# A change to a kernel

A Trainium2 kernel in raw Bass for eight cores. Each change is traced through the code before it is run; then its result is given, and at the end why.

## The inputs

From the reference program:

~~~python
kernel_name = 'mk_recurrent_d1_jaxref_2048_cb9241'
def setup_inputs(seed: int = 0):
    np.random.seed(seed)
    _w = jnp.asarray
    def _L0_attn_setup():
        import jax, jax.numpy as jnp
        import numpy as np
        B, L, DM, H, N = (4, 4096, 2048, 32, 128)
        HD = DM // H
        key = jax.random.key(seed)
        ks = jax.random.split(key, 6)
        x = jax.random.normal(ks[0], (B, L, DM), dtype=jnp.float32)
        Wx = jax.random.normal(ks[1], (DM, 2 * N + H), dtype=jnp.float32) * 0.02
        Wg = jax.random.normal(ks[2], (DM, DM), dtype=jnp.float32) * 0.02
        bg = jnp.zeros((DM,), dtype=jnp.float32)
        Wo = jax.random.normal(ks[3], (DM, DM), dtype=jnp.float32) * 0.02
        A = -1.0 + 0.1 * jax.random.normal(ks[4], (H, N), dtype=jnp.float32)
        Dp = jnp.ones((H,), dtype=jnp.float32)
        return {'x': x, 'Wx': Wx, 'Wg': Wg, 'bg': bg, 'Wo': Wo, 'A': A, 'Dp': Dp}
    _L0_attn_in = _L0_attn_setup()
    def _L0_ffn_setup():
        import jax, jax.numpy as jnp
        import numpy as np
        DIM = 2048
        INNER = 8192
        EPS_RMS = 1e-06
        EPS_Q = 1e-05
        def simple_rms_norm(x, dim):
            rms = jnp.sqrt(jnp.mean(x * x, axis=-1, keepdims=True) + EPS_RMS)
            return x / rms * dim ** (-0.5)
        def activation_quant(x):
            scale = 127.0 / jnp.clip(jnp.max(jnp.abs(x), axis=-1, keepdims=True), EPS_Q)
            return jnp.clip(jnp.round(x * scale), -128, 127) / scale
        def weight_quant(w):
            return jnp.sign(w) * jnp.mean(jnp.abs(w))
        def bit_linear(x, w, b, dim_in):
            x_norm = simple_rms_norm(x, dim_in)
            x_q = activation_quant(x_norm)
            w_q = weight_quant(w)
            return jnp.einsum('bsd,od->bso', x_q, w_q) + b
        key = jax.random.key(seed)
        k1, k2, k3, k4, k5 = jax.random.split(key, 5)
        bound1 = 1.0 / np.sqrt(DIM)
        bound2 = 1.0 / np.sqrt(INNER)
        return {'x': jax.random.normal(k1, (4, 2048, DIM), dtype=jnp.float32), 'w1': jax.random.uniform(k2, (INNER, DIM), jnp.float32, -bound1, bound1), 'b1': jax.random.uniform(k3, (INNER,), jnp.float32, -bound1, bound1), 'w2': jax.random.uniform(k4, (DIM, INNER), jnp.float32, -bound2, bound2), 'b2': jax.random.uniform(k5, (DIM,), jnp.float32, -bound2, bound2)}
    _L0_ffn_in = _L0_ffn_setup()
    _d = {
        "L0_attn_x": _L0_attn_in["x"],
        "L0_attn_Wx": _L0_attn_in["Wx"],
        "L0_attn_Wg": _L0_attn_in["Wg"],
        "L0_attn_bg": _L0_attn_in["bg"],
        "L0_attn_Wo": _L0_attn_in["Wo"],
        "L0_attn_A": _L0_attn_in["A"],
        "L0_attn_Dp": _L0_attn_in["Dp"],
        "L0_ffn_w1": _L0_ffn_in["w1"],
        "L0_ffn_b1": _L0_ffn_in["b1"],
        "L0_ffn_w2": _L0_ffn_in["w2"],
        "L0_ffn_b2": _L0_ffn_in["b2"],
    }
    _x0 = _d["L0_attn_x"]
    _d["L0_attn_x"] = jax.random.normal(jax.random.fold_in(jax.random.key(seed), 1), (4, 2048, 2048), dtype=_x0.dtype)
    del _x0
    return _d
~~~

## The kernel

This version passes the check below. Parts that the changes do not touch are left out, as marked.

~~~python
import numpy as np
import ml_dtypes
from contextlib import ExitStack
import concourse.bass as bass
import concourse.mybir as mybir
from concourse.bass_utils import run_bass_kernel_spmd
F32 = mybir.dt.float32
BF16 = mybir.dt.bfloat16
I32 = mybir.dt.int32
AF = mybir.ActivationFunctionType
ALU = mybir.AluOpType
AX = mybir.AxisListType
B_, T, D = 4, 2048, 2048
H, N, HD = 32, 128, 64
INNER = 8192
TOWN = 1024
NCORES = 8
SQD = float(np.sqrt(D))
MAGIC = 12582912.0
def build_program():
    nc = bass.Bass("TRN2", target_bir_lowering=False)
    def dram(name, shape, dt, kind="ExternalInput"):
        return nc.dram_tensor(name, shape, dt, kind=kind).ap()
# ... lines 24 to 33 left out
    w2_hbm = dram("w2blk", [64, 128, 2048], F32)
# ... lines 35 to 39 left out
    out_hbm = dram("out", [TOWN, D], F32, "ExternalOutput")
# ... lines 41 to 43 left out
    al2_hbm = dram("al2sc", [1, 128], F32, "Internal")
    EARLY = [[], [(0, 0), (0, 1)], [(0, 2)], [(0, 3), (1, 0)], [(0, 4), (1, 1), (1, 2)],
             [(0, 5), (1, 3), (1, 4)], [(0, 6), (1, 5), (1, 6)], [(0, 7), (1, 7)]]
    GROUPS = [g for tile in EARLY for g in tile] + [(ib, t) for ib in range(2, 16) for t in range(8)]
    BLOCK_END = [max(n for n, g in enumerate(GROUPS) if g[0] == ib) + 1 for ib in range(16)]
    def early_groups(L):
        first = sum(len(g) for g in EARLY[:L])
        return range(first, first + len(EARLY[L]))
    def other_tile(n):
        return 8 + (n - 16) // 2 if 16 <= n < 32 and n % 2 == 0 else None
    def proj_step(n):
        return n - 33 if 33 <= n < 37 else None
    def unit_of(n):
        return n - 38 if 38 <= n < 38 + 64 else None
    def gate_of(n):
        return n - 107 if 107 <= n < 123 else None
    ORDER2 = []
# ... lines 61 to 64 left out
    SIGNS2 = [sum(s for _, s, _ in ORDER2[:i + 1]) for i in range(len(ORDER2))]
    SUMS2 = [sum(a for _, _, a in ORDER2[:i + 1]) for i in range(len(ORDER2))]
    PLACE2 = {q: i for i, (q, sign, _) in enumerate(ORDER2) if sign}
    LAST_SUM = max(i for i in range(len(ORDER2)) if ORDER2[i][2])
    def sums_upto(q):
        return [i for i in range(PLACE2[q] + 1) if ORDER2[i][2]]
    def f2_tile_end(db, t):
        return 8 * (16 * db + 15) + t + 1 if db < 3 else 8 * 60 + 4 * (t + 1)
    with ExitStack() as ctx:
        base = nc.sbuf_base
        base = (base + 31) // 32 * 32
        def sb(name, at, cols, dt):
            return nc.alloc_sbuf_tensor_at(name, [128, cols], dt, offset=base + at)
        KB = 1024
# ... lines 79 to 87 left out
        alphas = sb("alphas", 1760, 96, F32)
        aw1 = sb("aw1", 2176, 128, F32)
# ... lines 90 to 107 left out
        Cfm = sb("Cfm", 174 * KB, TOWN, F32)
# ... lines 109 to 111 left out
        d_t = [sb(f"d{i}", (134 + 4 * i) * KB, TOWN, F32) for i in range(6)]
# ... lines 113 to 117 left out
        yfB = sb("yfB", 158 * KB, 16 * TOWN, BF16)
# ... lines 119 to 121 left out
        sev = [sb("sev0", 138 * KB, 512, F32), sb("sev1", 140 * KB, 512, F32), sb("sev2", 4 * KB, 512, F32)]
# ... lines 123 to 126 left out
        w2f = [sb(f"w2f{i}", (70 + 8 * i) * KB, 2048, F32) for i in range(3)]
        sg2 = [sb(f"sg2_{i}", (94 + 4 * i) * KB, 2048, BF16) for i in range(6)]
        b2B = sb("b2B_t", 118 * KB, D, F32)
        al2B = sb("al2B", 3584, 128, F32)
        zb8 = [sb(f"zb{i}", (126 + 2 * i) * KB, 512, F32) for i in range(8)]
        zb = zb8[:4]
# ... lines 133 to 136 left out
        pm = ctx.enter_context(nc.psum_tensor("pm", [128, 4096], F32))
        pmb = pm.bitcast(BF16)
        def S(name):
            return ctx.enter_context(nc.semaphore(name))
# ... lines 141 to 154 left out
        eB_set, e_set, hi_set, lo_set, C_set = S("eB_set"), S("e_set"), S("hi_set"), S("lo_set"), S("C_set")
        pu_done, dm_done, ln_done, ex_done, dd_done = S("pu_done"), S("dm_done"), S("ln_done"), S("ex_done"), S("dd_done")
        sc_done, yp_done, py_done = S("sc_done"), S("yp_done"), S("py_done")
# ... lines 158 to 165 left out
        wo_in = [S(f"wo_in{i}") for i in range(2)]
        wo_done, sev_done = S("wo_done"), S("sev_done")
        s_out = [S(f"s_out{i}") for i in range(3)]
        w2_in = [S(f"w2_in{i}") for i in range(3)]
        sgn2, abs2, f2_done = S("sgn2"), S("abs2"), S("f2_done")
        ev2_dve, ev2_act = S("ev2_dve"), S("ev2_act")
        S2_out = [S(f"S2_out{i}") for i in range(8)]
        al2_v, al2_out, al2_in = S("al2_dve"), S("al2_out"), S("al2_in")
        b2_in = S("b2_in")
        z_in = [S(f"z_in{i}") for i in range(4)]
# ... lines 176 to 178 left out
        fz_done, si_done, ms_done, ax_done = S("fz_done"), S("si_done"), S("ms_done"), S("ax_done")
        o_out = [S(f"o_out{i}") for i in range(4)]
        block = ctx.enter_context(nc.Block())
        def bank(b):
            return pm[:, b * 512:(b + 1) * 512]
        def bank_bf(b):
            return pmb[:, b * 1024:(b + 1) * 1024]
        def s_place(v):
            return sin[v % 2] if v < 24 else sin8[v - 24]
        def x_place(v):
            return xin[v % 2] if v < 24 else xin8[v - 24] if v < 28 else (sin + xin)[v - 28]
        def s_ready(v):
            return (s_in[v % 2], 16 * (v // 2 + 1)) if v < 24 else (s8_in[v - 24], 16)
        def x_ready(v):
            return (xf_in[v % 2], 16 * (v // 2 + 1)) if v < 24 else (x8_in[v - 24], 16)
        def wo_of(t):
            return range((0, 10, 18, 25, 32)[min(t, 4)], (10, 18, 25, 32, 32)[min(t, 4)])
        def by_chunks(dst, i, half):
            return dst.rearrange("p (k t) -> p k t", k=16)[:, 8 * half:8 * half + 8, i * 128:(i + 1) * 128]
        def src_bank(b):
            return bank_bf(b).rearrange("p (k t) -> p k t", k=8)
        @block.sync
        def _(e):
# ... lines 202 to 225 left out
            e.wait_ge(z_done, 32)
            def final_loads(v):
                db, t = v // 8, v % 8
                if v == 0:
                    for i in range(8):
                        e.wait_ge(S2_out[i], 16 * 3)
                if db < 3:
                    if v >= 4:
                        e.wait_ge(o_out[v % 4], 16 * (v // 4))
                    e.dma_start(out=zb[v % 4][:], in_=S2_hbm[v]).then_inc(z_in[v % 4], 16)
                    if v >= 2:
                        e.wait_ge(ms_done, v - 1)
                elif v == 24:
                    e.wait_ge(sgn2, 64)
                e.dma_start(out=s_place(v)[:], in_=s_hbm[v]).then_inc(s_ready(v)[0], 16)
                if 2 <= v < 24:
                    e.wait_ge(ax_done, v - 1)
                if v == 28:
                    e.wait_ge(ax_done, 24)
                e.dma_start(out=x_place(v)[:],
                            in_=x_hbm[TOWN + t * 128:TOWN + (t + 1) * 128, db * 512:(db + 1) * 512]
                            ).then_inc(x_ready(v)[0], 16)
            vs = list(range(24))
            for i, (q, sign, summed) in enumerate(ORDER2):
                if i >= 3:
                    e.wait_ge(sgn2, SIGNS2[i - 3])
                    e.wait_ge(abs2, SUMS2[i - 3])
                e.dma_start(out=w2f[i % 3][:], in_=w2_hbm[q]).then_inc(w2_in[i % 3], 16)
                if i == 8:
                    e.wait_ge(q2_done, 64)
                    for j in range(3):
                        e.wait_ge(s_out[j], 16 * (11, 11, 10)[j])
                    e.dma_start(out=b2B[:], in_=b2B_hbm).then_inc(b2_in, 16)
                if i == LAST_SUM + 2:
                    e.wait_ge(al2_v, 1)
                    e.dma_start(out=al2_hbm.rearrange("o p -> p o"), in_=alphas[:, 81:82]).then_inc(al2_out, 16)
                    e.wait_ge(al2_out, 16)
                    e.dma_start(out=al2B[:], in_=al2_hbm.broadcast_to([128, 128])).then_inc(al2_in, 16)
                if sign and q >= 53:
                    for v in vs[2 * (q - 53):2 * (q - 53) + 2]:
                        final_loads(v)
            for v in range(22, 32):
                final_loads(v)
            for b in range(4):
                e.wait_ge(o_out[b], 16 * 8)
        @block.scalar
        def _(e):
# ... lines 273 to 275 left out
            def sign1(q):
                ib = q // 4
                if q % 4 == 0 and ib >= 2:
                    e.wait_ge(f1_done, BLOCK_END[ib - 2])
                e.wait_ge(w1_in[q % 3], 16 * (q // 3 + 1))
                e.activation(out=sl[ib % 2][:, (q % 4) * 2048:(q % 4 + 1) * 2048], in_=w1f[q % 3][:],
                             func=AF.Sign).then_inc(sgn1, 1)
            def store1(n):
                ib, t = GROUPS[n]
                e.wait_ge((ev1_dve, ev1_act)[n % 2], n // 2 + 1)
                e.dma_start(out=S1_hbm[t, ib], in_=ev1[n % 4][:]).then_inc(s1_out[n % 4], 16)
            def evict1(n):
                if n % 2:
                    e.wait_ge(f1_done, n + 1)
                    if n >= 4:
                        e.wait_ge(s1_out[n % 4], 16 * (n // 4))
                    e.activation(out=ev1[n % 4][:], in_=bank(n % 4), func=AF.Copy).then_inc(ev1_act, 1)
                    store1(n - 1)
                    store1(n)
            def own_sums(L):
                o = 24 * (L % 2)
                e.wait_ge(x_in[L % 2], 16 * (L // 2 + 1))
                if L >= 2:
                    e.wait_ge(tr_done, 2 * (L - 1))
                    e.wait_ge(nb_done, L - 1)
                e.activation(out=xnb[L % 2][:], in_=xt[L % 2][:], func=AF.Identity,
                             accum_out=ls[:, o:o + 1]).then_inc(ln_a, 1)
                e.wait_ge(ln_a, 2 * L + 1)
                e.activation(out=xnb[L % 2][:], in_=xt[L % 2][:], func=AF.Square,
                             accum_out=ls[:, o + 1:o + 2]).then_inc(ln_a, 1)
            def normed(L):
                o = 24 * (L % 2)
                e.wait_ge(nb_done, L + 1)
                if L >= 8:
                    e.wait_ge(tr_done, 2 * (L - 1))
                else:
                    e.wait_ge(ln_a, 2 * L + 2)
                e.activation(out=xnb[L % 2][:], in_=xt[L % 2][:], func=AF.Identity, scale=ls[:, o + 10:o + 11],
                             bias=ls[:, o + 12:o + 13]).then_inc(xn_done, 1)
            def evict_xn(L):
                e.wait_ge(tr_done, 2 * L + 1)
                e.activation(out=by_chunks(xnT_ow if L < 8 else xnT_ot, L % 8, 0), in_=src_bank(4),
                             func=AF.Copy).then_inc(evx_a, 1)
            own_sums(0)
            for L in range(8):
# ... lines 321 to 330 left out
                for half in range(2):
                    e.wait_ge(trk_done, 2 * L + half + 1)
                    e.activation(out=by_chunks(k1T, L, half), in_=src_bank(6 + half), func=AF.Copy).then_inc(evk, 1)
            for n in early_groups(7):
                evict1(n)
            for j in range(4):
                sign1(8 + j)
            def project(p):
# ... lines 339 to 341 left out
                if p == 0:
                    e.wait_ge(xn_done, 16)
                e.activation(out=eB[:, c0:c0 + 512], in_=bank(6), func=AF.Exp).then_inc(eB_set, 1)
                e.wait_ge(pE_done, p + 1)
                if p >= 1:
                    e.wait_ge(lo_set, p)
                if idx < 2:
                    e.activation(out=etmp[:64], in_=bank(7)[:64], func=AF.Exp, bias=maskc[:64, 0:1]).then_inc(e_set, 1)
                else:
                    e.activation(out=etmp[:64], in_=bank(7)[:64], func=AF.Exp).then_inc(e_set, 1)
            def unit(r):
                h, d, a = r // 2, d_t[r % 6], a_t[r % 3]
                e.wait_ge(dm_done, r + 1)
                e.activation(out=d[:], in_=d[:], func=AF.Ln, bias=1.0).then_inc(ln_done, 1)
                e.wait_ge(ln_done, r + 1)
                if r >= 3:
                    e.wait_ge(sc_done, r - 2)
                e.activation(out=a[:], in_=d[:], func=AF.Exp, scale=At[:, h:h + 1]).then_inc(ex_done, 1)
                e.wait_ge(ex_done, r + 1)
                e.activation(out=d[:], in_=d[:], func=AF.Square).then_inc(dd_done, 1)
            for n in range(16, 128):
                L, p, r, c = other_tile(n), proj_step(n), unit_of(n), gate_of(n)
# ... lines 364 to 375 left out
                if c is not None:
                    e.wait_ge(pg_done, c + 1)
                    if c >= 1:
                        e.wait_ge(yf_done, c)
                    e.activation(out=gt[:], in_=pm[:, 3072:4096], func=AF.Sigmoid, bias=bgc[:, c:c + 1]).then_inc(gt_done, 1)
                if n % 2 == 0 and n // 8 < 15:
                    sign1(4 * (n // 8 + 1) + (n % 8) // 2)
                evict1(n)
            def wo_evict(u):
                e.wait_ge(wo_done, u + 1)
                if u >= 3:
                    e.wait_ge(s_out[u % 3], 16 * (u // 3))
                e.activation(out=sev[u % 3][:], in_=bank(u % 4), func=AF.Copy).then_inc(sev_done, 1)
                e.wait_ge(sev_done, u + 1)
                e.dma_start(out=s_hbm[u], in_=sev[u % 3][:]).then_inc(s_out[u % 3], 16)
            for t in range(8):
                us = list(wo_of(t))
                for c in range(4):
                    n = 4 * t + c
                    rc = row[:, c * 2048:(c + 1) * 2048]
                    e.wait_ge(z_done, n + 1)
                    e.activation(out=rc, in_=rc, func=AF.Gelu).then_inc(ge_done, 1)
                for c in range(4):
                    n = 4 * t + c
# ... lines 400 to 406 left out
                    if c == 0 and t == 1:
                        for i in range(4):
                            e.wait_ge(s1_out[i], 16 * 32)
                    if c == 0 and t == 4:
                        e.wait_ge(wo_done, 32)
                    e.activation(out=k2T[t][:, 0:2048], in_=row[:, c * 2048:(c + 1) * 2048], func=AF.Square,
                                 accum_out=hs[:, c:c + 1]).then_inc(sq2_done, 1)
                    for u in us[3 * c:3 * c + 3]:
                        wo_evict(u)
                if t == 7:
                    for q in range(2):
                        e.wait_ge(w2_in[q], 16)
                        e.activation(out=sg2[q][:], in_=w2f[q][:], func=AF.Sign).then_inc(sgn2, 1)
                for p in range(8):
                    n = 8 * t + p
                    e.wait_ge(tp_done, n + 1)
                    e.activation(out=k2T[t][:, p * 1024:(p + 1) * 1024], in_=bank_bf(4 + n % 2), func=AF.Copy).then_inc(tev_done, 1)
            def store_out(v):
                e.wait_ge(ax_done, v + 1)
                e.dma_start(out=out_hbm[(v % 8) * 128:(v % 8 + 1) * 128, (v // 8) * 512:(v // 8 + 1) * 512],
                            in_=zb[v % 4][:]).then_inc(o_out[v % 4], 16)
            def silu(v):
                e.wait_ge(fz_done, v + 1)
                e.activation(out=zb[v % 4][:], in_=zb[v % 4][:], func=AF.Silu).then_inc(si_done, 1)
            for db in range(4):
                for q in range(16 * db + 5, min(64, 16 * db + 21)) if db else range(2, 21):
                    i = PLACE2[q]
                    e.wait_ge(w2_in[i % 3], 16 * (i // 3 + 1))
                    if q < 6:
                        e.wait_ge(q2_done, 64)
                    else:
                        e.wait_ge(f2_done, 8 * (q - 5))
                    e.activation(out=sg2[q % 6][:], in_=w2f[i % 3][:], func=AF.Sign).then_inc(sgn2, 1)
                    if q >= 54:
                        for v in (2 * (q - 54), 2 * (q - 54) + 1):
                            silu(v)
                            if v >= 2:
                                store_out(v - 2)
                if db < 3:
                    for t in range(1, 8, 2):
                        v = 8 * db + t
# ... lines 448 to 450 left out
                        else:
                            for i in range(2):
                                e.wait_ge(s_out[i], 16 * 11)
                        e.activation(out=zb8[v % 8][:], in_=bank(t), func=AF.Copy).then_inc(ev2_act, 1)
            for v in range(20, 32):
                silu(v)
                store_out(v - 2)
            for v in range(30, 32):
                store_out(v)
        @block.vector
        def _(e):
            ns = 0
            e.memset(onesf[:], 1.0).then_inc(ones_set, 1)
            def abs_sum1(q):
                e.wait_ge(w1_in[q % 3], 16 * (q // 3 + 1))
                e.reduce_sum(out=aw1[:, q:q + 1], in_=w1f[q % 3][:], axis=AX.X, apply_absolute_value=True).then_inc(abs1, 1)
            def evict1(n):
                if n % 2 == 0:
                    e.wait_ge(f1_done, n + 1)
                    if n >= 4:
                        e.wait_ge(s1_out[n % 4], 16 * (n // 4))
                    e.tensor_copy(ev1[n % 4][:], bank(n % 4)).then_inc(ev1_dve, 1)
            def evict_xn(L):
                e.wait_ge(tr_done, 2 * L + 2)
                e.tensor_copy(by_chunks(xnT_ow if L < 8 else xnT_ot, L % 8, 1), src_bank(5)).then_inc(evx_d, 1)
            def extremes(L):
                o = 24 * (L % 2)
                e.wait_ge(x_in[L % 2], 16 * (L // 2 + 1))
                e.reduce_max(out=ls[:, o + 2:o + 3], in_=xt[L % 2][:], axis=AX.X).then_inc(mm_done, 1)
                e.tensor_reduce(out=ls[:, o + 3:o + 4], in_=xt[L % 2][:], axis=AX.X, op=ALU.min).then_inc(mm_done, 1)
            extremes(0)
            for L in range(8):
                o = 24 * (L % 2)
                def c_(i, w=1):
                    return ls[:, o + i:o + i + w]
# ... lines 486 to 560 left out
            def other_bias(L):
                o = 24 * (L % 2)
                e.wait_ge(pw_done, L + 1)
                e.scalar_tensor_tensor(out=ls[:, o + 12:o + 13], in0=ls[:, o + 4:o + 5], scalar=-1.0,
                                       in1=ls[:, o + 10:o + 11], op0=ALU.mult, op1=ALU.mult).then_inc(nb_done, 1)
            def project(p):
                idx = (2, 3, 0, 1)[p]
                c0 = idx * 512
                e.wait_ge(e_set, p + 1)
                e.tensor_copy(ehl[:64, c0:c0 + 512], etmp[:64]).then_inc(hi_set, 1)
                e.wait_ge(hi_set, p + 1)
                e.tensor_sub(ehl[32:64, c0:c0 + 512], etmp[32:64], ehl[32:64, c0:c0 + 512]).then_inc(lo_set, 1)
                if idx >= 2:
                    e.wait_ge(pC_done, p + 1)
                    e.tensor_copy(Cfm[:, p * 512:(p + 1) * 512], bank(6)).then_inc(C_set, 1)
            def product(r):
                if r == 0:
                    e.wait_ge(eB_set, 4)
                    e.wait_ge(pE_done, 4)
                if r >= 6:
                    if r % 2:
                        e.wait_ge(py_done, (r - 5) // 2)
                    else:
                        e.wait_ge(sc_done, r - 4)
                half = r % 2
                e.wait_ge(pu_done, r + 1)
                e.tensor_mul(d_t[r % 6][:], eB[:, half * TOWN:(half + 1) * TOWN], pm[:, 2048:3072]).then_inc(dm_done, 1)
            def scan(r):
                d = d_t[r % 6]
                e.wait_ge(ex_done, r + 1)
                e.wait_ge(dd_done, r + 1)
                if r % 2:
                    e.wait_ge(sc_done, r)
                e.tensor_tensor_scan(out=d[:], data0=a_t[r % 3][:], data1=d[:],
                                     initial=d_t[(r - 1) % 6][:, TOWN - 1:TOWN] if r % 2 else 0.0,
                                     op0=ALU.mult, op1=ALU.add).then_inc(sc_done, 1)
            for n in range(16, 128):
                L, p, r, c = other_tile(n), proj_step(n), unit_of(n), gate_of(n)
                if n == 16:
                    e.wait_ge(const_in, 16 * 6)
# ... lines 601 to 610 left out
                    product(r)
                if 38 + 2 <= n < 38 + 66:
                    scan(n - 40)
                if n == 106:
                    e.wait_ge(py_done, 32)
                    e.tensor_copy(yhl[:64], pm[:64, 3072:4096]).then_inc(yhi_set, 1)
                    e.wait_ge(yhi_set, 1)
                    e.tensor_sub(yhl[32:64], pm[32:64, 3072:4096], yhl[32:64]).then_inc(ylo_set, 1)
                if c is not None:
# ... lines 620 to 625 left out
                    e.wait_ge(gt_done, c + 1)
                    e.tensor_mul(yfB[:, c * TOWN:(c + 1) * TOWN], sf[:], gt[:]).then_inc(yf_done, 1)
                if n % 2 == 0 and n // 8 < 15:
                    abs_sum1(4 * (n // 8 + 1) + (n % 8) // 2)
                evict1(n)
                if n == 120:
                    e.wait_ge(abs1, 64)
                    e.reduce_sum(out=alphas[:, 82:83], in_=aw1[:, 0:64], axis=AX.X).then_inc(al_v, 1)
            e.wait_ge(al_p, 1)
            e.tensor_scalar(out=a1col[:, 0:8], in0=qsm[:, 64:72], scalar1=bank(4)[:, 0:1],
# ... lines 636 to 638 left out
            for t in range(8):
# ... lines 640 to 648 left out
                e.wait_ge(mx_done, 4 * t + 4)
                e.reduce_max(out=hs[:, 8:9], in_=hs[:, 4:8], axis=AX.X).then_inc(hst, 1)
                e.wait_ge(sq2_done, 4 * t + 4)
                e.reduce_sum(out=hs[:, 9:10], in_=hs[:, 0:4], axis=AX.X).then_inc(hst, 1)
                e.wait_ge(hst, 6 * t + 2)
                e.tensor_scalar(out=hs[:, 11:12], in0=hs[:, 9:10], scalar1=1.0, scalar2=1e-6 * INNER,
# ... lines 655 to 676 left out
            for db in range(3):
                for i in sums_upto(16 * db + 20)[done:]:
                    q = ORDER2[i][0]
                    e.wait_ge(w2_in[i % 3], 16 * (i // 3 + 1))
                    e.reduce_sum(out=aw1[:, 64 + q:65 + q], in_=w2f[i % 3][:], axis=AX.X,
                                 apply_absolute_value=True).then_inc(abs2, 1)
                    done += 1
                for t in range(0, 8, 2):
                    v = 8 * db + t
                    e.wait_ge(f2_done, f2_tile_end(db, t))
                    if v >= 8:
                        e.wait_ge(S2_out[v % 8], 16 * (v // 8))
                    else:
                        for i in range(2):
                            e.wait_ge(s_out[i], 16 * 11)
                    e.tensor_copy(zb8[v % 8][:], bank(t)).then_inc(ev2_dve, 1)
            e.wait_ge(abs2, 64)
            e.reduce_sum(out=alphas[:, 81:82], in_=aw1[:, 64:128], axis=AX.X).then_inc(al2_v, 1)
            e.wait_ge(al2_in, 16)
            e.reduce_sum(out=alphas[:, 83:84], in_=al2B[:], axis=AX.X).then_inc(al2_v, 1)
            e.wait_ge(al2_v, 2)
            e.tensor_scalar(out=a1col[:, 16:24], in0=a1col[:, 8:16], scalar1=alphas[:, 83:84],
                            scalar2=1.0 / (127.0 * INNER * D), op0=ALU.mult, op1=ALU.mult).then_inc(al2_v, 1)
            e.wait_ge(al2_v, 3)
            e.wait_ge(b2_in, 16)
            def times_s(v):
                e.wait_ge(si_done, v + 1)
                e.wait_ge(*s_ready(v))
                e.tensor_mul(zb[v % 4][:], zb[v % 4][:], s_place(v)[:]).then_inc(ms_done, 1)
            for v in range(32):
                db, t = v // 8, v % 8
                if db < 3:
                    e.wait_ge(z_in[v % 4], 16 * (v // 4 + 1))
                    src = zb[v % 4][:]
                else:
                    e.wait_ge(f2_done, f2_tile_end(3, t))
                    e.wait_ge(o_out[v % 4], 16 * (v // 4))
                    src = bank(t)
                e.scalar_tensor_tensor(out=zb[v % 4][:], in0=src, scalar=a1col[:, 16 + t:17 + t],
                                       in1=b2B[:, db * 512:(db + 1) * 512], op0=ALU.mult, op1=ALU.add).then_inc(fz_done, 1)
                if v >= 1:
                    times_s(v - 1)
            times_s(31)
        @block.tensor
        def _(e):
            def group1(n):
                ib, t = GROUPS[n]
                if n >= 4:
                    e.wait_ge((ev1_dve, ev1_act)[n % 2], n // 2 - 1)
                if ib < 2:
                    e.wait_ge(evk, 2 * (t + 1))
                for k in range(16):
                    if k % 4 == 0 and (n < 16 or t == 0):
                        e.wait_ge(sgn1, 4 * ib + k // 4 + 1)
                    m = e.matmul(bank(n % 4), k1T[:, k * TOWN + t * 128:k * TOWN + (t + 1) * 128],
                                 sl[ib % 2][:, k * 512:(k + 1) * 512], start=(k == 0), stop=(k == 15))
                m.then_inc(f1_done, 1)
            def turn(L):
                e.wait_ge(xn_done, L + 1)
                for half in range(2):
                    if L >= 1:
                        e.wait_ge((evx_a, evx_d)[half], L)
                    for k in range(8 * half, 8 * half + 8):
                        m = e.transpose(bank_bf(4 + half)[:, (k % 8) * 128:(k % 8 + 1) * 128],
                                        xnb[L % 2][:, k * 128:(k + 1) * 128], eyeb[:])
                    m.then_inc(tr_done, 1)
# ... lines 743 to 755 left out
            def project(p):
# ... lines 757 to 764 left out
                else:
                    e.wait_ge(C_set, min(p, 2))
                    e.wait_ge(eB_set, p)
                    e.wait_ge(e_set, p)
# ... lines 769 to 778 left out
            def spread(r):
                h, half = r // 2, r % 2
                if r == 0:
                    e.wait_ge(lo_set, 4)
                    e.wait_ge(sel_in, 32)
                else:
                    e.wait_ge(dm_done, r)
                for tc in range(2):
                    m = e.matmul(bank(4 + tc), bsel[:64, h * 128:(h + 1) * 128],
                                 ehl[:64, half * TOWN + tc * 512:half * TOWN + (tc + 1) * 512], start=True, stop=True)
                m.then_inc(pu_done, 1)
            def y_sum(h):
                if h == 0:
                    e.wait_ge(eB_set, 4)
                    e.wait_ge(e_set, 4)
                e.wait_ge(yp_done, h + 1)
                for tc in range(2):
                    m = e.matmul(bank(6 + tc)[:64], onehot[:, 31 - h:95 - h],
                                 d_t[(2 * h + 1) % 6][:, tc * 512:(tc + 1) * 512], start=(h == 0), stop=(h == H - 1))
                m.then_inc(py_done, 1)
# ... lines 799 to 817 left out
            for n in range(16, 128):
# ... lines 819 to 830 left out
                if n == 125:
                    e.wait_ge(sf_done, 16)
                    e.wait_ge(al_v, 1)
                    e.wait_ge(ones_set, 1)
                    e.matmul(bank(4)[:, 0:1], onesf[:], alphas[:, 82:83], start=True, stop=True).then_inc(al_p, 1)
            def wo_group(u):
                db, t = u // 8, u % 8
# ... lines 838 to 841 left out
                    e.wait_ge(yf_done, 16)
                if t == 0:
                    e.wait_ge(wo_in[db % 2], 16 * (db // 2 + 1))
                if u >= 4:
                    e.wait_ge(sev_done, u - 3)
                for k in range(16):
                    m = e.matmul(bank(u % 4), yfB[:, k * TOWN + t * 128:k * TOWN + (t + 1) * 128],
                                 WoB[db % 2][:, k * 512:(k + 1) * 512], start=(k == 0), stop=(k == 15))
                m.then_inc(wo_done, 1)
            for t in range(8):
# ... lines 852 to 863 left out
            def group2(q, t):
                db, g = q // 16, q % 16
                if q == 0:
                    e.wait_ge(tev_done, 64)
                    e.wait_ge(sev_done, 32)
                elif g == 0:
                    e.wait_ge((ev2_dve, ev2_act)[t % 2], 4 * (db - 1) + t // 2 + 1)
                for c in range(4):
                    ic = 4 * g + c
                    m = e.matmul(bank(t), k2T[t][:, ic * 128:(ic + 1) * 128], sg2[q % 6][:, c * 512:(c + 1) * 512],
                                 start=(ic == 0), stop=(ic == 63))
                m.then_inc(f2_done, 1)
            for q in range(60):
                e.wait_ge(sgn2, q + 1)
                for t in range(8):
                    group2(q, t)
            e.wait_ge(sgn2, 64)
            for t in range(8):
                for q in range(60, 64):
                    group2(q, t)
        @block.gpsimd
        def _(e):
            def x_load(L):
                r0 = TOWN + L * 128 if L < 8 else (L - 8) * 128
                e.dma_start(out=xt[L % 2][:], in_=x_hbm[r0:r0 + 128, :]).then_inc(x_in[L % 2], 16)
# ... lines 889 to 914 left out
            def wg_load(c):
                e.dma_start(out=WgB[c % 3][:], in_=Wg_hbm[c]).then_inc(wg_in[c % 3], 16)
            e.wait_ge(pE_done, 4)
            wg_load(0)
            for h in range(H):
                e.wait_ge(sc_done, 2 * h + 2)
                if h == 0:
                    e.wait_ge(C_set, 2)
                d = d_t[(2 * h + 1) % 6]
                e.tensor_mul(d[:], d[:], Cfm[:]).then_inc(yp_done, 1)
            wg_load(1)
            wg_load(2)
            def wo_load(db):
                if db >= 2:
                    e.wait_ge(wo_done, 8 * (db - 1))
                e.dma_start(out=WoB[db % 2].rearrange("p (k c) -> p k c", k=16),
                            in_=Wo_hbm[:, db * 512:(db + 1) * 512].rearrange("(k p) c -> p k c", p=128)
                            ).then_inc(wo_in[db % 2], 16)
# ... lines 933 to 946 left out
                e.tensor_tensor(out=hs[:, 10:11], in0=hs[:, 11:12], in1=pexp[:, 0:1], op=ALU.pow).then_inc(pw2_done, 1)
                if t == 0:
                    wo_load(3)
            for db in range(3):
                for t in range(8):
                    v = 8 * db + t
                    e.wait_ge((ev2_dve, ev2_act)[t % 2], 4 * db + t // 2 + 1)
                    e.dma_start(out=S2_hbm[v], in_=zb8[v % 8][:]).then_inc(S2_out[v % 8], 16)
            for v in range(32):
                e.wait_ge(ms_done, v + 1)
                e.wait_ge(*x_ready(v))
                e.tensor_add(zb[v % 4][:], zb[v % 4][:], x_place(v)[:]).then_inc(ax_done, 1)
    return nc
def host_inputs(full):
    x = np.asarray(full["L0_attn_x"], np.float32)
    Wx = np.asarray(full["L0_attn_Wx"], np.float32)
    WxP = np.concatenate([Wx[:, :N], Wx[:, 2 * N:], Wx[:, 2 * N:], Wx[:, N:2 * N]], axis=1)
    WxP = np.ascontiguousarray(WxP.reshape(16, 128, 320).transpose(1, 0, 2)).reshape(128, 16 * 320)
    Wg = np.asarray(full["L0_attn_Wg"], np.float32)
    Wgb = np.ascontiguousarray(Wg.reshape(16, 128, 16, 128).transpose(2, 1, 0, 3)).reshape(16, 128, 2048)
    bg = np.asarray(full["L0_attn_bg"], np.float32)
    Wo = np.ascontiguousarray(np.asarray(full["L0_attn_Wo"], np.float32))
    A = np.asarray(full["L0_attn_A"], np.float32)
    Dp = np.asarray(full["L0_attn_Dp"], np.float32)
    w1 = np.asarray(full["L0_ffn_w1"], np.float32)
    b1 = np.asarray(full["L0_ffn_b1"], np.float32)
    w2 = np.asarray(full["L0_ffn_w2"], np.float32)
    b2 = np.asarray(full["L0_ffn_b2"], np.float32)
    At = np.ascontiguousarray(A.T)
    Dpc = np.ascontiguousarray(np.repeat(Dp, HD).reshape(16, 128).T)
    bgc = np.ascontiguousarray(bg.reshape(16, 128).T)
    w1blk = np.ascontiguousarray(w1.reshape(16, 512, 4, 4, 128).transpose(0, 2, 4, 3, 1)).reshape(64, 128, 2048)
    w2blk = np.ascontiguousarray(w2.reshape(4, 512, 16, 4, 128).transpose(0, 2, 4, 3, 1)).reshape(64, 128, 2048)
    b1B = np.ascontiguousarray(np.broadcast_to(b1, (128, INNER)))
    b2B = np.ascontiguousarray(np.broadcast_to(b2, (128, D)))
    onehot = np.zeros((128, 95), np.float32)
    onehot[:, 31] = 1
    onehot[:, 63] = 1
    selst = np.zeros((64, 16, 128), ml_dtypes.bfloat16)
    for c in range(16):
        for p in range(128):
            h = (c * 128 + p) // HD
            selst[h, c, p] = 1
            selst[32 + h, c, p] = 1
    bsel = np.zeros((64, H, 128), ml_dtypes.bfloat16)
    for h in range(H):
        bsel[h, h, :] = 1
        bsel[32 + h, h, :] = 1
    eyeb = np.eye(128).astype(ml_dtypes.bfloat16)
    shared = dict(Wx=WxP, Wg=Wgb, bgc=bgc, Wo=Wo, At=At, Dpc=Dpc, w1blk=w1blk, b1B=b1B, w2blk=w2blk, b2B=b2B,
                  onehot=onehot, selst=selst.reshape(64, 16 * 128), bsel=bsel.reshape(64, H * 128), eyeb=eyeb)
    in_maps = []
    for c in range(NCORES):
        b, gg = c // 2, c % 2
        if gg == 1:
            xs = np.ascontiguousarray(x[b])
        else:
            xs = np.ascontiguousarray(
                np.concatenate([np.zeros((TOWN, D), np.float32), x[b, :TOWN]], axis=0))
        m = dict(shared)
        m["x_sh"] = xs
        m["maskc"] = np.full((64, 1), 0.0 if gg == 1 else -40.0, np.float32)
        in_maps.append(m)
    return in_maps
def assemble(results):
    out = np.empty((B_, T, D), np.float32)
    for c in range(NCORES):
        b, gg = c // 2, c % 2
        out[b, gg * TOWN:(gg + 1) * TOWN, :] = results[c]["out"]
    return out
def kernel(**inputs):
    in_maps = host_inputs(inputs)
    nc = build_program()
    res = run_bass_kernel_spmd(nc, in_maps, core_ids=list(range(NCORES)))
    return assemble(res.results)
~~~

## The check

Each version is built for the chip and then run in the instruction-level simulator with its race detector on. The run must end, and the outputs must be finite and agree with the reference within bounds. A version can fail by a data race, a semaphore race, a deadlock, NaN or inf, wrong values, a read of memory that it has not written, or a refusal by the build. The simulator fills memory that was never written with NaN and refuses most reads of bytes that still belong to an earlier tile.

## Change 1, to the kernel above

~~~diff
--- before.py
+++ after.py
@@ -166,7 +166,7 @@
         wo_in = [S(f"wo_in{i}") for i in range(2)]
         wo_done, sev_done = S("wo_done"), S("sev_done")
         s_out = [S(f"s_out{i}") for i in range(3)]
-        w2_in = [S(f"w2_in{i}") for i in range(3)]
+        w2_in, w2p_in = [S(f"w2_in{i}") for i in range(3)], [S(f"w2p_in{i}") for i in range(3)]
         sgn2, abs2, f2_done = S("sgn2"), S("abs2"), S("f2_done")
         ev2_dve, ev2_act = S("ev2_dve"), S("ev2_act")
         S2_out = [S(f"S2_out{i}") for i in range(8)]
@@ -183,6 +183,11 @@
             return pm[:, b * 512:(b + 1) * 512]
         def bank_bf(b):
             return pmb[:, b * 1024:(b + 1) * 1024]
+        def w2_ready(i):
+            first = PLACE2[48]
+            if i < first:
+                return w2_in[i % 3], 16 * (i // 3 + 1)
+            return w2p_in[i % 3], 16 * ((i - first) // 3 + 1)
         def s_place(v):
             return sin[v % 2] if v < 24 else sin8[v - 24]
         def x_place(v):
@@ -193,6 +198,8 @@
             return (xf_in[v % 2], 16 * (v // 2 + 1)) if v < 24 else (x8_in[v - 24], 16)
         def wo_of(t):
             return range((0, 10, 18, 25, 32)[min(t, 4)], (10, 18, 25, 32, 32)[min(t, 4)])
+        def wo_bank(u):
+            return bank((0, 1, 2, 3, 6, 7)[u % 6])
         def by_chunks(dst, i, half):
             return dst.rearrange("p (k t) -> p k t", k=16)[:, 8 * half:8 * half + 8, i * 128:(i + 1) * 128]
         def src_bank(b):
@@ -245,27 +252,26 @@
                 e.dma_start(out=x_place(v)[:],
                             in_=x_hbm[TOWN + t * 128:TOWN + (t + 1) * 128, db * 512:(db + 1) * 512]
                             ).then_inc(x_ready(v)[0], 16)
-            vs = list(range(24))
-            for i, (q, sign, summed) in enumerate(ORDER2):
+            def store_out(v):
+                e.wait_ge(ax_done, v + 1)
+                e.dma_start(out=out_hbm[(v % 8) * 128:(v % 8 + 1) * 128, (v // 8) * 512:(v // 8 + 1) * 512],
+                            in_=zb[v % 4][:]).then_inc(o_out[v % 4], 16)
+            for i in range(PLACE2[48]):
                 if i >= 3:
                     e.wait_ge(sgn2, SIGNS2[i - 3])
                     e.wait_ge(abs2, SUMS2[i - 3])
-                e.dma_start(out=w2f[i % 3][:], in_=w2_hbm[q]).then_inc(w2_in[i % 3], 16)
+                e.dma_start(out=w2f[i % 3][:], in_=w2_hbm[ORDER2[i][0]]).then_inc(w2_in[i % 3], 16)
                 if i == 8:
                     e.wait_ge(q2_done, 64)
                     for j in range(3):
                         e.wait_ge(s_out[j], 16 * (11, 11, 10)[j])
                     e.dma_start(out=b2B[:], in_=b2B_hbm).then_inc(b2_in, 16)
-                if i == LAST_SUM + 2:
-                    e.wait_ge(al2_v, 1)
-                    e.dma_start(out=al2_hbm.rearrange("o p -> p o"), in_=alphas[:, 81:82]).then_inc(al2_out, 16)
-                    e.wait_ge(al2_out, 16)
-                    e.dma_start(out=al2B[:], in_=al2_hbm.broadcast_to([128, 128])).then_inc(al2_in, 16)
-                if sign and q >= 53:
-                    for v in vs[2 * (q - 53):2 * (q - 53) + 2]:
-                        final_loads(v)
-            for v in range(22, 32):
+            for v in range(32):
                 final_loads(v)
+                if v >= 2:
+                    store_out(v - 2)
+            for v in range(30, 32):
+                store_out(v)
             for b in range(4):
                 e.wait_ge(o_out[b], 16 * 8)
         @block.scalar
@@ -385,7 +391,7 @@
                 e.wait_ge(wo_done, u + 1)
                 if u >= 3:
                     e.wait_ge(s_out[u % 3], 16 * (u // 3))
-                e.activation(out=sev[u % 3][:], in_=bank(u % 4), func=AF.Copy).then_inc(sev_done, 1)
+                e.activation(out=sev[u % 3][:], in_=wo_bank(u), func=AF.Copy).then_inc(sev_done, 1)
                 e.wait_ge(sev_done, u + 1)
                 e.dma_start(out=s_hbm[u], in_=sev[u % 3][:]).then_inc(s_out[u % 3], 16)
             for t in range(8):
@@ -411,37 +417,31 @@
                         e.wait_ge(wo_done, 32)
                     e.activation(out=k2T[t][:, 0:2048], in_=row[:, c * 2048:(c + 1) * 2048], func=AF.Square,
                                  accum_out=hs[:, c:c + 1]).then_inc(sq2_done, 1)
-                    for u in us[3 * c:3 * c + 3]:
-                        wo_evict(u)
                 if t == 7:
                     for q in range(2):
                         e.wait_ge(w2_in[q], 16)
                         e.activation(out=sg2[q][:], in_=w2f[q][:], func=AF.Sign).then_inc(sgn2, 1)
+                for u in us:
+                    wo_evict(u)
                 for p in range(8):
                     n = 8 * t + p
                     e.wait_ge(tp_done, n + 1)
                     e.activation(out=k2T[t][:, p * 1024:(p + 1) * 1024], in_=bank_bf(4 + n % 2), func=AF.Copy).then_inc(tev_done, 1)
-            def store_out(v):
-                e.wait_ge(ax_done, v + 1)
-                e.dma_start(out=out_hbm[(v % 8) * 128:(v % 8 + 1) * 128, (v // 8) * 512:(v // 8 + 1) * 512],
-                            in_=zb[v % 4][:]).then_inc(o_out[v % 4], 16)
             def silu(v):
                 e.wait_ge(fz_done, v + 1)
                 e.activation(out=zb[v % 4][:], in_=zb[v % 4][:], func=AF.Silu).then_inc(si_done, 1)
             for db in range(4):
                 for q in range(16 * db + 5, min(64, 16 * db + 21)) if db else range(2, 21):
                     i = PLACE2[q]
-                    e.wait_ge(w2_in[i % 3], 16 * (i // 3 + 1))
+                    e.wait_ge(*w2_ready(i))
                     if q < 6:
                         e.wait_ge(q2_done, 64)
                     else:
                         e.wait_ge(f2_done, 8 * (q - 5))
                     e.activation(out=sg2[q % 6][:], in_=w2f[i % 3][:], func=AF.Sign).then_inc(sgn2, 1)
-                    if q >= 54:
-                        for v in (2 * (q - 54), 2 * (q - 54) + 1):
+                    if 53 <= q < 63:
+                        for v in range((q - 53) * 12 // 5, (q - 52) * 12 // 5):
                             silu(v)
-                            if v >= 2:
-                                store_out(v - 2)
                 if db < 3:
                     for t in range(1, 8, 2):
                         v = 8 * db + t
@@ -452,11 +452,8 @@
                             for i in range(2):
                                 e.wait_ge(s_out[i], 16 * 11)
                         e.activation(out=zb8[v % 8][:], in_=bank(t), func=AF.Copy).then_inc(ev2_act, 1)
-            for v in range(20, 32):
+            for v in range(24, 32):
                 silu(v)
-                store_out(v - 2)
-            for v in range(30, 32):
-                store_out(v)
         @block.vector
         def _(e):
             ns = 0
@@ -594,6 +591,12 @@
                 e.tensor_tensor_scan(out=d[:], data0=a_t[r % 3][:], data1=d[:],
                                      initial=d_t[(r - 1) % 6][:, TOWN - 1:TOWN] if r % 2 else 0.0,
                                      op0=ALU.mult, op1=ALU.add).then_inc(sc_done, 1)
+            def weigh(h):
+                e.wait_ge(sc_done, 2 * h + 2)
+                if h == 0:
+                    e.wait_ge(C_set, 2)
+                d = d_t[(2 * h + 1) % 6]
+                e.tensor_mul(d[:], d[:], Cfm[:]).then_inc(yp_done, 1)
             for n in range(16, 128):
                 L, p, r, c = other_tile(n), proj_step(n), unit_of(n), gate_of(n)
                 if n == 16:
@@ -611,6 +614,10 @@
                     product(r)
                 if 38 + 2 <= n < 38 + 66:
                     scan(n - 40)
+                    if n % 2 == 0 and n >= 42:
+                        weigh((n - 42) // 2)
+                if n == 104:
+                    weigh(31)
                 if n == 106:
                     e.wait_ge(py_done, 32)
                     e.tensor_copy(yhl[:64], pm[:64, 3072:4096]).then_inc(yhi_set, 1)
@@ -677,10 +684,13 @@
             for db in range(3):
                 for i in sums_upto(16 * db + 20)[done:]:
                     q = ORDER2[i][0]
-                    e.wait_ge(w2_in[i % 3], 16 * (i // 3 + 1))
+                    e.wait_ge(*w2_ready(i))
                     e.reduce_sum(out=aw1[:, 64 + q:65 + q], in_=w2f[i % 3][:], axis=AX.X,
                                  apply_absolute_value=True).then_inc(abs2, 1)
                     done += 1
+                if db == 2:
+                    e.wait_ge(abs2, 64)
+                    e.reduce_sum(out=alphas[:, 81:82], in_=aw1[:, 64:128], axis=AX.X).then_inc(al2_v, 1)
                 for t in range(0, 8, 2):
                     v = 8 * db + t
                     e.wait_ge(f2_done, f2_tile_end(db, t))
@@ -690,8 +700,6 @@
                         for i in range(2):
                             e.wait_ge(s_out[i], 16 * 11)
                     e.tensor_copy(zb8[v % 8][:], bank(t)).then_inc(ev2_dve, 1)
-            e.wait_ge(abs2, 64)
-            e.reduce_sum(out=alphas[:, 81:82], in_=aw1[:, 64:128], axis=AX.X).then_inc(al2_v, 1)
             e.wait_ge(al2_in, 16)
             e.reduce_sum(out=alphas[:, 83:84], in_=al2B[:], axis=AX.X).then_inc(al2_v, 1)
             e.wait_ge(al2_v, 2)
@@ -703,6 +711,10 @@
                 e.wait_ge(si_done, v + 1)
                 e.wait_ge(*s_ready(v))
                 e.tensor_mul(zb[v % 4][:], zb[v % 4][:], s_place(v)[:]).then_inc(ms_done, 1)
+            def plus_x(v):
+                e.wait_ge(ms_done, v + 1)
+                e.wait_ge(*x_ready(v))
+                e.tensor_add(zb[v % 4][:], zb[v % 4][:], x_place(v)[:]).then_inc(ax_done, 1)
             for v in range(32):
                 db, t = v // 8, v % 8
                 if db < 3:
@@ -716,7 +728,11 @@
                                        in1=b2B[:, db * 512:(db + 1) * 512], op0=ALU.mult, op1=ALU.add).then_inc(fz_done, 1)
                 if v >= 1:
                     times_s(v - 1)
+                if v >= 2:
+                    plus_x(v - 2)
             times_s(31)
+            plus_x(30)
+            plus_x(31)
         @block.tensor
         def _(e):
             def group1(n):
@@ -842,10 +858,10 @@
                     e.wait_ge(yf_done, 16)
                 if t == 0:
                     e.wait_ge(wo_in[db % 2], 16 * (db // 2 + 1))
-                if u >= 4:
-                    e.wait_ge(sev_done, u - 3)
+                if u >= 6:
+                    e.wait_ge(sev_done, u - 5)
                 for k in range(16):
-                    m = e.matmul(bank(u % 4), yfB[:, k * TOWN + t * 128:k * TOWN + (t + 1) * 128],
+                    m = e.matmul(wo_bank(u), yfB[:, k * TOWN + t * 128:k * TOWN + (t + 1) * 128],
                                  WoB[db % 2][:, k * 512:(k + 1) * 512], start=(k == 0), stop=(k == 15))
                 m.then_inc(wo_done, 1)
             for t in range(8):
@@ -916,12 +932,7 @@
                 e.dma_start(out=WgB[c % 3][:], in_=Wg_hbm[c]).then_inc(wg_in[c % 3], 16)
             e.wait_ge(pE_done, 4)
             wg_load(0)
-            for h in range(H):
-                e.wait_ge(sc_done, 2 * h + 2)
-                if h == 0:
-                    e.wait_ge(C_set, 2)
-                d = d_t[(2 * h + 1) % 6]
-                e.tensor_mul(d[:], d[:], Cfm[:]).then_inc(yp_done, 1)
+            e.wait_ge(yp_done, 32)
             wg_load(1)
             wg_load(2)
             def wo_load(db):
@@ -947,15 +958,28 @@
                 e.tensor_tensor(out=hs[:, 10:11], in0=hs[:, 11:12], in1=pexp[:, 0:1], op=ALU.pow).then_inc(pw2_done, 1)
                 if t == 0:
                     wo_load(3)
-            for db in range(3):
+            def spill(db):
                 for t in range(8):
                     v = 8 * db + t
                     e.wait_ge((ev2_dve, ev2_act)[t % 2], 4 * db + t // 2 + 1)
                     e.dma_start(out=S2_hbm[v], in_=zb8[v % 8][:]).then_inc(S2_out[v % 8], 16)
-            for v in range(32):
-                e.wait_ge(ms_done, v + 1)
-                e.wait_ge(*x_ready(v))
-                e.tensor_add(zb[v % 4][:], zb[v % 4][:], x_place(v)[:]).then_inc(ax_done, 1)
+            def w2_load(i):
+                e.wait_ge(sgn2, SIGNS2[i - 3])
+                e.wait_ge(abs2, SUMS2[i - 3])
+                e.dma_start(out=w2f[i % 3][:], in_=w2_hbm[ORDER2[i][0]]).then_inc(w2p_in[i % 3], 16)
+            spill(0)
+            spill(1)
+            for q in range(48, 51):
+                w2_load(PLACE2[q])
+            e.wait_ge(al2_v, 1)
+            e.dma_start(out=al2_hbm.rearrange("o p -> p o"), in_=alphas[:, 81:82]).then_inc(al2_out, 16)
+            e.wait_ge(al2_out, 16)
+            e.dma_start(out=al2B[:], in_=al2_hbm.broadcast_to([128, 128])).then_inc(al2_in, 16)
+            for q in range(51, 53):
+                w2_load(PLACE2[q])
+            spill(2)
+            for q in range(53, 64):
+                w2_load(PLACE2[q])
     return nc
 def host_inputs(full):
     x = np.asarray(full["L0_attn_x"], np.float32)
~~~

### Trace

1. Hunks in order.
   - `w2p_in[0..2]` are three new semaphores; `w2_ready(i)` selects between `w2_in` and `w2p_in` at `PLACE2[48]`.
   - `wo_bank` spreads the Wo groups over banks 0,1,2,3,6,7.
   - Sync stops its w2 loads at `PLACE2[48]`, loses the al2 transfers, then alternates `final_loads(v)` with `store_out(v - 2)`.
   - ScalarE evicts Wo after all four squares, uses `w2_ready`, spreads silus over q=53..62 and loses the stores.
   - VectorE takes `weigh(h)` and `plus_x(v)`, and moves the alpha-2 sum into db=2.
   - TensorE waits `sev_done` u-5 from u=6.
   - GpSimd drops both multiply/add loops and takes w2 loads q=48..63 and al2.

2. Is a Wo bank overwritten before its eviction? Group u reuses the bank of u-6, and `e.wait_ge(sev_done, u - 5)` means evictions 0..u-6 are complete. u=6 waits for 1, u=15 for 10, u=31 for 26. `wo_evict` reads `wo_bank(u)`, the same function.

3. Are banks 6 and 7 free for u=4,5, which have no sev wait? Their printed last users are `y_sum`, `yhl` and the gates. The sigmoid reads `pm[:, 3072:4096]`, then `gt_done`, then `yf_done`; wo_group contains `e.wait_ge(yf_done, 16)`, though its condition is left out. The ScalarE copies that evict the transposes read `bank_bf(4 + n % 2)`, banks 4 and 5. Later `group2(0, t)` waits `sev_done` 32 before touching any bank.

4. Does evicting late stall something? In tile 0 TensorE has u=0..9; u=6 waits for eviction 0, which now follows four squares instead of one. All four gelus already preceded any eviction, so tile 0's z values were needed before too. GpSimd's `wo_load(3)` waits `wo_done` 16; u=15 needs only `sev_done` 10, supplied by tile 0. At t=4, `wo_done` 32 is waited on after tile 3 evicted 25..31. For t=7 `us` is empty, so the swap with the two signs changes nothing.

5. `weigh` on VectorE. At n=42 `scan(2)` precedes `weigh(0)`, which needs `sc_done` 2; scans 0 and 1 ran at 40 and 41. It multiplies d_t[1] by Cfm, written under `C_set` 2 and waited for. Scans with odd r take their initial value from an even r's buffer, which `weigh` never touches. `weigh(30)` falls at n=102, `weigh(31)` at 104.

6. Can the moved multiply form a cycle? `product(7)` at n=45 waits `py_done` 1, and `weigh(0)` is issued at 42, earlier in VectorE order. Generally `weigh(h)` is at 2h+42 and the product that needs it at 2h+45. The TensorE position of `y_sum(h)` is left out; a call placed before the spread that VectorE's n=2h+42 needs would lock. At the end, `yhl` at n=106 waits `py_done` 32, after `weigh(31)`. Nothing printed shows a lock. `wg_load(1)` now follows `yp_done` 32 explicitly.

7. The w2 split. The lines that fill ORDER2 are left out. `sums_upto(52)` must give all 64 sums before `abs2` 64, so the last sum lies at or before `PLACE2[52]`. The old al2 transfer came after load `LAST_SUM + 2`; the new one comes after load 50, which fits a last sum at `PLACE2[48]`. A last sum at place 51 or 52 would block GpSimd on `al2_v`, and sum-only entries among q=48..63 would go unloaded. No printed line shows either.

8. With contiguous places, i-first = 0,1,2 wait 16 on three semaphores, 3 waits 32, and 15 waits 96, matching six loads of that slot. Slot reuse across queues: `w2_load` waits `SIGNS2[i - 3]` and `SUMS2[i - 3]`, so the consumers of the sync-loaded block have finished. The Trainium skill's DMA page warns that two DMAs in flight sharing a semaphore can fill each other's count; the separate w2p_in set, with each slot reloaded only after consumption, avoids it.

9. GpSimd order. `spill(1)` needs db=1 evictions, which use signs to q=36, loaded by sync. Then 48..50, al2, 51 and 52, `spill(2)`. VectorE db=2 waits for its sums, writes alphas[:,81], then evicts; ScalarE signs to q=52 before its evictions. Both get their loads before `spill(2)` waits. VectorE waits `al2_in` only after its db=2 copies. al2_v 2 comes after al2_in, so `al2_v` 1 is met only by the column-81 sum.

10. Final phase, first trips. Sync issues loads 0 and 1, then zb[2]. VectorE does fz 0, 1; silu 0, 1 come at q=53 (`range(0, 2)`). VectorE's `times_s(0)` gives `ms_done` 1, fz(2) uses the already issued zb[2], then `times_s(1)` and `plus_x(0)` give `ax_done` 1. Sync finishes load 2 and issues `store_out(0)`. Load 3 needs ms 2 and ax 2; `plus_x(1)` comes after fz(3), whose zb[3] was issued first, and silu(2) at q=54. Load 4 waits `o_out[0]` 16, from the store at v=2.

11. Is ScalarE's sign chain held by silus? q=62 covers `range(21, 24)`, all with db<3 and needing no final TensorE result; then q=63 raises `sgn2` to 64. w2 loads on GpSimd have no direct wait on stores. So the silus cannot starve group2 of signs.

12. Last trips. fz(24) waits `o_out[0]` 96: stores 0,4,..,20, the last issued at sync v=22. fz(26) needs store 22, issued at v=24 after `sgn2` 64, already reachable; it needs ax 23, given in VectorE's v=24. fz(31) needs store 27 at v=29, ax 28 from VectorE v=29. `plus_x(30)` and `plus_x(31)` follow, then two stores and `o_out` 128 each.

13. Reuse of the staging buffers: `final_loads(0)` still waits all eight `S2_out` at 48, which only `spill(2)` supplies, before writing zb, sin or xin. sin reloads wait ms v-1, xin reloads ax v-1. v≥24 waits `sgn2` 64. s_hbm reads follow the three `s_out` waits at i=8 on the same queue. `plus_x` waits `ms_done`, which covers the VectorE pipeline hazard named by the skill's VectorE page.

14. Operands are legal: multiplies and adds in SBUF on VectorE, plain f32 copies on the GpSimd queue, no PSUM on GpSimd. Forecast: a pass. The riskiest new access is the GpSimd load of w2f[i % 3] across the queue handover, closed by `e.wait_ge(sgn2, SIGNS2[i - 3])` and its `abs2` partner. The residual risk is a deadlock from unprinted ORDER2 or `y_sum` placement.

Verdict before the run: it passes the check (chance of passing: 83 in 100).

### Result

The version passed the check. It also gave the right result on a Trainium2 chip.

## Why change 1 passed

A near version deadlocked:

~~~text
DeadlockException: Deadlock detected!
simulate(): machine quiescent with 5 timeline(s) still parked — deadlock:
  Core 0: SP waits for PL, PL waits for ACT, ACT waits for DVE, DVE waits for SP.
  Core 0: SP is stuck at I-621 (EventSemaphore, just after kernel.py:263): S2_out1 (Sem196) is 32 and must be >= 48. PL I-12451 (DMACopy, kernel.py:965) would add 16, but comes 1 instruction after I-12450, where PL is stuck.
  Core 0: PL is stuck at I-12450 (EventSemaphore, just before kernel.py:965): ev2_act (Sem194) is 8 and must be >= 9. ACT I-2771 (Activation, kernel.py:454) would add 1, but comes 20 instructions after I-2751, where ACT is stuck; 3 more instructions would add to it.
[cut]
~~~

From that version to this one:

~~~diff
--- before.py
+++ after.py
@@ -440,6 +440,6 @@
                         e.wait_ge(f2_done, 8 * (q - 5))
                     e.activation(out=sg2[q % 6][:], in_=w2f[i % 3][:], func=AF.Sign).then_inc(sgn2, 1)
-                    if q >= 50 and q < 62:
-                        for v in (2 * (q - 50), 2 * (q - 50) + 1):
+                    if 53 <= q < 63:
+                        for v in range((q - 53) * 12 // 5, (q - 52) * 12 // 5):
                             silu(v)
                 if db < 3:
~~~

ScalarE runs its queue in order, so a `silu` placed before the db=2 evictions closes a ring. In the near version the condition starts at q=50. The db=2 loop covers q=37 to 52 and comes before `e.activation(out=zb8[v % 8][:], in_=bank(t), func=AF.Copy)`. ScalarE therefore stopped in the silus, on `fz_done`, with those evictions still queued.

The message agrees: ev2_act is 8 and must be 9, and its increment comes 20 instructions after I-2751, where ACT is stuck. GpSimd's `spill(2)` waits for that ninth count. Sync's `final_loads(0)` waits for `S2_out` 48, and S2_out1 stands at 32. VectorE's first `fz_done` needs `z_in`, which Sync has not loaded. The message gives the ring as SP, PL, ACT, DVE, SP. The message as shown is cut before ACT's own line, but it has ACT waiting for DVE, and among the signs and silus of q=50 to 52 only `silu` waits for a VectorE count; with no `fz_done` given yet, ACT sits in `silu(0)`.

Here `if 53 <= q < 63:` puts the first silu in db=3, after all db=2 evictions. `spill(2)` can then finish, the final loads begin and `fz_done` 1 arrives. At q=62 the last range is 21 to 23, so q=63 still signs and `sgn2` reaches 64. The rule comes from the code's own waits and from the skill's strict FIFO for ScalarE.

The trace in hindsight. The forecast was right. Steps 9, 10 and 13 hold the deciding facts: ScalarE evicts db=2 after q=52, its silus begin at q=53, and `final_loads(0)` needs the `S2_out` 48 that `spill(2)` supplies. No step joins them. Step 11 tests only whether silus hold back the signs, and step 14 calls the w2f handover the riskiest access, so the nearest failure was passed over.

Steps 6 and 7 left open the `y_sum` placement and the contents of ORDER2, which are left out; the pass settles that neither locks in the simulator, and the chip run gave the right result.

To carry over. When work that waits on a later phase is spread into an engine's earlier loop, find for each spread piece the last instruction of that loop which its own wait needs, directly or through other engines, and check that the piece is queued after it.
